# A change to a kernel

A Trainium2 kernel in raw Bass. Each change is traced through the code before it is run; then its result is given, and at the end why.

## The inputs

From the reference program:

~~~python
kernel_name = 'mk_seq_postln_d1_jaxref_r4_cb6094'
_drawn_inputs = setup_inputs
def setup_inputs(seed: int=0):
    np.random.seed(seed)
    _w = jnp.asarray
    def _L0_attn_setup():
        import jax, jax.numpy as jnp
        import numpy as np
        B, T, D = (4, 1024, 256)
        def _rmsnorm(y, w):
            return y * jax.lax.rsqrt(jnp.mean(y * y, axis=-1, keepdims=True) + 1e-06) * w
        key = jax.random.key(seed)
        ks = jax.random.split(key, 6)
        std = np.sqrt(2.0 / D).astype(np.float32)
        return {'x': jax.random.normal(ks[0], (B, T, D), dtype=jnp.float32), 'Wr': jax.random.normal(ks[1], (D, D), dtype=jnp.float32) * std, 'Wk': jax.random.normal(ks[2], (D, D), dtype=jnp.float32) * std, 'Wv': jax.random.normal(ks[3], (D, D), dtype=jnp.float32) * std, 'Wo': jax.random.normal(ks[4], (D, D), dtype=jnp.float32) * std, 'decay': jnp.ones((D,), dtype=jnp.float32) * 0.99, 'ln_w': jnp.ones((D,), dtype=jnp.float32)}
    _L0_attn_in = _L0_attn_setup()
    def _L0_ffn_setup():
        import jax, jax.numpy as jnp
        import numpy as np
        def _binarize(w):
            alpha = jax.lax.stop_gradient(jnp.mean(jnp.abs(w), axis=1, keepdims=True))
            bw = alpha * jnp.sign(w)
            return w + jax.lax.stop_gradient(bw - w)
        key = jax.random.key(seed)
        k1, k2, k3, k4, k5 = jax.random.split(key, 5)
        D, H = (256, 1024)
        x = jax.random.normal(k1, (64, 196, D), dtype=jnp.float32)
        w1 = jax.random.normal(k2, (H, D), dtype=jnp.float32) * 0.02
        b1 = jax.random.normal(k3, (H,), dtype=jnp.float32) * 0.02
        w2 = jax.random.normal(k4, (D, H), dtype=jnp.float32) * 0.02
        b2 = jax.random.normal(k5, (D,), dtype=jnp.float32) * 0.02
        return {'x': x, 'w1': w1, 'b1': b1, 'w2': w2, 'b2': b2}
    _L0_ffn_in = _L0_ffn_setup()
    _d = {'L0_attn_x': _L0_attn_in['x'], 'L0_attn_Wr': _L0_attn_in['Wr'], 'L0_attn_Wk': _L0_attn_in['Wk'], 'L0_attn_Wv': _L0_attn_in['Wv'], 'L0_attn_Wo': _L0_attn_in['Wo'], 'L0_attn_decay': _L0_attn_in['decay'], 'L0_attn_ln_w': _L0_attn_in['ln_w'], 'L0_ffn_w1': _L0_ffn_in['w1'], 'L0_ffn_b1': _L0_ffn_in['b1'], 'L0_ffn_w2': _L0_ffn_in['w2'], 'L0_ffn_b2': _L0_ffn_in['b2']}
    _x0 = _d['L0_attn_x']
    _d['L0_attn_x'] = jax.random.normal(jax.random.fold_in(jax.random.key(seed), 1), (8, 2048, 256), dtype=_x0.dtype)
    del _x0
    return _d
def setup_inputs(seed=0):
    import zlib
    import numpy as np
    out = dict(_drawn_inputs(seed))
    spreads = {'L0_attn_decay': (0.9900000095367432, 0.2), 'L0_attn_ln_w': (1.0, 0.2)}
    factors = {'L0_ffn_b1': 8.0, 'L0_ffn_b2': 2.923}
    for name, (base, spread) in spreads.items():
        noise = np.random.default_rng([zlib.crc32(name.encode()), seed]).standard_normal(out[name].shape)
        drawn = base * np.exp(spread * noise) if base else spread * noise
        out[name] = jnp.asarray(drawn.astype(out[name].dtype))
    for name, factor in factors.items():
        out[name] = (out[name] * factor).astype(out[name].dtype)
    return out
~~~

## The kernel

This version passes the check below. Parts that the changes do not touch are left out, as marked.

~~~python
import concourse.bass as bass
from concourse import mybir
from contextlib import ExitStack
P = 128
def postln_layer_kernel(nc, x, Wr, Wk, Wv, Wo, decay, ln_w, w1, b1, w2, b2, out):
    fp32, fp16, bf16 = mybir.dt.float32, mybir.dt.float16, mybir.dt.bfloat16
    ALU, ACT, AX = mybir.AluOpType, mybir.ActivationFunctionType, mybir.AxisListType
    B, T, D = x.shape
    H = w1.shape[0]
    CH = 512
    CPB = T // CH
    NCH = B * CPB
    TT = CH // P
    DC = D // P
    HC = H // P
# ... lines 16 to 22 left out
    CLIP_SCALE, LOG_CLIP = 1e-10, 23.025850929940457
    CLIP_DEC = 1e-7
    x_v = x.rearrange("b (c tt p) d -> (b c) p tt d", c=CPB, p=P)
    out_v = out.rearrange("b (c tt p) d -> (b c) p tt d", c=CPB, p=P)
    ctx = ExitStack()
    with ctx:
        def sb(name, shape, dt=fp32):
            return ctx.enter_context(nc.sbuf_tensor(name, shape, dt))
        def sem(name):
            return ctx.enter_context(nc.semaphore(name))
        ident = sb("ident", [P, P])
# ... lines 34 to 36 left out
        ones_16 = sb("ones_16", [P, P], bf16)
        proj_hi = sb("proj_hi", [P, 3, DC, D], fp16)
        proj_lo = sb("proj_lo", [P, 3, DC, D], fp16)
        wo_hi = sb("wo_hi", [P, DC, D], fp16)
        wo_lo = sb("wo_lo", [P, DC, D], fp16)
        wo_inv = sb("wo_inv", [P, 1])
# ... lines 43 to 49 stand in the diff
        fold = sb("fold", [P, TT, P // TT])
        quarter = sb("quarter", [P, TT, TT])
        y_part = sb("y_part", [P, TT, TT])
        ms_all = sb("ms_all", [P, TT, TT])
        x_sq = sb("x_sq", [P, TT, D], bf16)
        hid_scale = sb("hid_scale", [P, 1])
        decay_f = sb("decay_f", [P, DC, CH])
        clip_g = sb("clip_g", [P, DC, T])
        w_inv = sb("w_inv", [P, 3])
        proj_in = sb("proj_in", [P, 3, DC, D])
        wo_in = sb("wo_in", [P, DC, D])
        w1_in = sb("w1_in", [P, HC, D])
        w2_in = sb("w2_in", [P, DC, H])
# ... lines 63 to 70 stand in the diff
        lnw_scl = sb("lnw_scl", [P, DC])
        alpha1 = sb("alpha1", [P, HC])
        alpha2 = sb("alpha2", [P, DC])
        hid_bound = sb("hid_bound", [P, 2, HC])
        x_in = [sb(f"x_in{n}", [P, TT, D]) for n in range(CPB)]
        x_scl = sb("x_scl", [P, CPB, 5])
# ... lines 77 to 79 left out
        x_hi, x_lo = x_t[:, 0], x_t[:, 1]
        r_tanh = sb("r_tanh", [P, DC, CH])
        k_sb = sb("k_sb", [P, DC, CH])
        kvg = sb("kvg", [P, DC, CH])
        state = [sb(f"state{n}", [P, DC, CH]) for n in range(2)]
        y = sb("y", [P, DC, CH])
        y_hi = sb("y_hi", [P, DC, CH], fp16)
        y_lo = sb("y_lo", [P, DC, CH], fp16)
        bounds = sb("bounds", [P, DC + 1])
# ... lines 89 to 92 left out
        y_sq = sb("y_sq", [P, DC, CH])
        y_sqs = sb("y_sqs", [P, CH])
# ... lines 95 to 104 left out
        res = [sb(f"res{n}", [P, TT, D]) for n in range(CPB)]
        x1_st = sb("x1_st", [P, 2, TT, D], fp16)
        x1_t = sb("x1_t", [P, 2, TT, DC, P], fp16)
        x1_hi, x1_lo = x1_t[:, 0], x1_t[:, 1]
        hid = sb("hid", [P, HC, CH])
        hid_hi = sb("hid_hi", [P, HC, CH], fp16)
        hid_lo = sb("hid_lo", [P, HC, CH], fp16)
# ... lines 112 to 124 left out
        ps_o = ctx.enter_context(nc.psum_tensor("ps_o", [P, 2, CH], fp32))
        ps_f = ctx.enter_context(nc.psum_tensor("ps_f", [P, 2, CH], fp32))
        ps_r = ctx.enter_context(nc.psum_tensor("ps_r", [P, 3, CH], fp32))
        ps_s = ctx.enter_context(nc.psum_tensor("ps_s", [P, CH], fp32))
        f1_bank = [ps_f[:, 0, :], ps_f[:, 1, :], ps_r[:, 2, :]]
        NF = len(f1_bank)
        proj_bank = [ps_o[:, 0, :], ps_o[:, 1, :], ps_f[:, 0, :]]
# ... lines 132 to 148 stand in the diff
        s_sgn, s_sgn2, s_ready = sem("sgn_s"), sem("sgn2_s"), sem("weights_ready_s")
        s_w1T, s_w2T = sem("w1T_s"), sem("w2T_s")
        s_winv, s_wscl, s_proj_hi, s_alpha = sem("winv_s"), sem("wscl_s"), sem("proj_hi_s"), sem("alpha_s")
        s_clip, s_exp = sem("clip_s"), sem("exp_s")
        s_lnw, s_wo_hi = sem("lnw_s"), sem("wo_hi_s")
        s_passed = [sem("passed_pool_s"), sem("passed_dve_s")]
        s_x_in = [sem(f"x_in_s{n}") for n in range(CPB)]
        s_xscl, s_xun = sem("xscl_s"), sem("xun_s")
        s_xtmp = sem("xtmp_s")
        s_tx, s_xh, s_xl, s_xt = sem("tx_s"), sem("xh_s"), sem("xl_s"), sem("xt_s")
        s_proj, s_r, s_kg, s_kvg = sem("proj_s"), sem("r_s"), sem("kg_s"), sem("kvg_s")
        s_scan, s_y, s_ysq, s_ysqs = sem("scan_s"), sem("y_s"), sem("ysq_s"), sem("ysqs_s")
        s_yq, s_yq2, s_yscl, s_yinv2, s_yh, s_yl = (sem(n) for n in (
            "yq_s", "yq2_s", "yscl_s", "yinv2_s", "yh_s", "yl_s"))
        s_bounds, s_xbounds = sem("bounds_s"), sem("xbounds_s")
        s_sums, s_root = sem("sums_s"), sem("root_s")
        s_fold, s_ypart, s_msall = sem("fold_s"), sem("ypart_s"), sem("msall_s")
        s_o, s_ms, s_rms, s_u = sem("o_s"), sem("ms_s"), sem("rms_s"), sem("u_s")
        s_ust, s_umv, s_uve, s_urstd = sem("ust_s"), sem("umv_s"), sem("uve_s"), sem("urstd_s")
        s_x1, s_t1, s_x1h, s_x1l, s_x1t = sem("x1_s"), sem("t1_s"), sem("x1h_s"), sem("x1l_s"), sem("x1t_s")
        s_hh_odd = sem("hh_odd_s")
        s_issued = sem("issued_s")
        s_f1, s_gelu, s_hh, s_hl = sem("f1_s"), sem("gelu_s"), sem("hh_s"), sem("hl_s")
        s_f2, s_zmul, s_x1b, s_zadd = sem("f2_s"), sem("zmul_s"), sem("x1b_s"), sem("zadd_s")
        s_diag, s_arow = sem("diag_s"), sem("arow_s")
        s_hidden, s_hread, s_row = sem("hidden_s"), sem("hidden_read_s"), sem("alpha2_row_s")
        s_xsq, s_xroot = sem("xsq_s"), sem("xroot_s")
        s_zst, s_zmv, s_zve, s_zrstd, s_zout = sem("zst_s"), sem("zmv_s"), sem("zve_s"), sem("zrstd_s"), sem("zout_s")
        s_zlast = sem("zlast_s")
        s_uneg, s_ushift = sem("uneg_s"), sem("ushift_s")
        s_zneg, s_zshift = sem("zneg_s"), sem("zshift_s")
        s_stored = [sem(f"stored_s{n}") for n in range(CPB)]
        def stand_alone(eng):
            eng.sem_inc(s_passed[eng is nc.vector], 1)
        def steps_of(eng, prologue, step):
            prologue()
            with eng.Fori(0, B - 1) as b:
                for j in range(CPB):
                    step(b * CPB + j, b, j, NCH)
            for j in range(CPB):
                step((B - 1) * CPB + j, B - 1, j, CPB - j)
# ... lines 190 to 193 left out
        def tile_groups(left):
            n = HC // 2 if left > 2 else 1
            return [slice(h, h + n) for h in range(0, HC, n)]
        POOL_TILES = [[2, 3], [1, 3, 5, 6]]
        ACT_TILES = [[h for h in range(HC) if h not in tiles] for tiles in POOL_TILES]
        pairs = [slice(h, h + 2) for h in range(0, HC, 2)]
        block = ctx.enter_context(nc.Block())
        @block.sync
# ... lines 202 to 213 stand in the diff
            load(1, 0, 1)
            sp.dma_start(wo_in[:, :, :], Wo.rearrange("(c p) d -> p c d", p=P)).then_inc(s_wo_in, 16)
# ... lines 216 to 223 stand in the diff
            sp.wait_ge(s_sgn, 1)
            sp.dma_start(w1T[:, :, :, :].rearrange("p hc dc t -> p (hc dc) t"),
                         w1_sgn[:, :, :].rearrange("p hc d -> p (hc d)"), transpose=True).then_inc(s_w1T, 16)
            sp.wait_ge(s_sgn2, 1)
            sp.dma_start(w2T[:, :, :, :].rearrange("p dc hc t -> p (dc hc) t"),
                         w2_sgn[:, :, :].rearrange("p dc h -> p (dc h)"), transpose=True).then_inc(s_w2T, 16)
            def transpose(dst, src):
                return sp.dma_start(dst[:, :, :, :, :].rearrange("p s tt dc t -> p (s tt dc) t"),
                                    src[:, :, :, :].rearrange("p s tt d -> p (s tt d)"), transpose=True)
            def step(i, b, j, left):
                if left > 4:
                    sp.wait_ge(s_u, TT * i + TT)
                    load(i + 4, b + 1, j)
                if left > 2:
                    sp.wait_ge(s_x1l, i + 2)
                    sp.wait_ge(s_f1, HC * i + HC)
                    sp.sem_inc(s_issued, 1)
                    transpose(x1_t, x1_st).then_inc(s_x1t, 16)
                if left > 3:
                    sp.wait_ge(s_xl, i + 4)
                    sp.wait_ge(s_proj, 6 * i + 18)
                    sp.sem_inc(s_issued, 1)
                    transpose(x_t, x_st).then_inc(s_xt, 16)
                if left == 1:
                    for part in (slice(0, 2), slice(2, 3), slice(3, TT)):
                        if part.stop <= TT // 2:
                            sp.wait_ge(s_zout, TT * i + TT + part.stop)
                        else:
                            sp.wait_ge(s_zlast, part.stop - TT // 2)
                        sp.dma_start(out_v[i][:, part], res[j][:, part, :]).then_inc(s_stored[j], 16)
            steps_of(sp, lambda: None, step)
            for n in range(CPB):
                sp.wait_ge(s_stored[n], 16 + 16 * B + (32 if n == CPB - 1 else 0))
        @block.tensor
        def _(pe):
            def transposes(dst, src, c, tts=range(TT)):
                for tt in tts:
                    for dc in range(DC):
                        last = nc.tensor.transpose(banks(dst)[:, tt, dc * P:(dc + 1) * P],
                                                   src[:, tt, dc * P:(dc + 1) * P], ident[:, :])
                return last
            def TX(c, b, j, first=False, slot=0):
                if not first:
                    pe.wait_ge(s_kg, DC * c)
                    pe.wait_ge(s_kvg, DC * c)
                pe.wait_ge(s_x_in[j], 16 * b + 16)
                transposes(x_bank[slot][:, 0:DC, :], x_in[j], c).then_inc(s_tx, 1)
            def R(c, first, looped=True, ecs=range(DC), slot=0, ms=range(3)):
# ... lines 272 to 278 stand in the diff
                            pe.wait_ge(s_kg, DC * c + ec)
                        if m == 1 and (ec or slot):
                            pe.wait_ge(s_kvg, DC * c + ec)
                        if m == 2 and (ec or not first):
                            pe.wait_ge(s_r, DC * c + ec)
# ... lines 284 to 293 stand in the diff
                                n += 1
                        last.then_inc(s_proj, 1)
            def sum_rows(c):
                pe.wait_ge(s_ypart, c + 1)
                nc.tensor.matmul(ps_sums, fold[:, :, :].rearrange("p q t -> p (q t)"),
                                 y_part[:, :, :].rearrange("p tt q -> p (tt q)"), start=True,
                                 stop=True).then_inc(s_sums, 1)
            def O(c, k, last_chunk=False):
# ... lines 302 to 308 left out
                elif k == 1:
# ... lines 310 to 329 left out
            def T1(c, j, first):
                if not first:
                    pe.wait_ge(s_gelu, HC * c)
                for tt in range(TT):
                    pe.wait_ge(s_x1, TT * c + tt + 1)
                    last = transposes(ps_f[:, :, :], res[j], c, (tt,))
                last.then_inc(s_t1, 1)
            def F1(c, left, tiles=range(HC), moved=False, gates=2, sums_of=None):
                if moved:
                    pe.wait_ge(s_x1t, 16 * c + 16)
                pe.wait_ge(s_x1h, c + 1)
                pe.wait_ge(s_x1l, c + 1)
                for hc in tiles:
# ... lines 343 to 352 left out
                    for dc in range(DC):
                        for n, xx in enumerate((x1_hi, x1_lo)):
# ... lines 355 to 361 left out
            def idle_products(bank, n):
                for _ in range(n):
                    nc.tensor.transpose(bank[:, 0:P], ident[:, :], ident[:, :])
            def sum_xbound(c):
                pe.wait_ge(s_xsq, c + 1)
                nc.tensor.matmul(ps_bounds[:, DC:DC + 1], ones_16[:, :], bounds_16[:, DC:DC + 1], start=True,
                                 stop=True).then_inc(s_xbounds, 1)
            def sum_bounds(c, left):
                pe.wait_ge(s_ysq, 2 * c + 2)
                n = DC
                if left > 4:
                    pe.wait_ge(s_xsq, c + 3)
# ... lines 374 to 426 left out
            def proj_transposes(n):
                pe.wait_ge(s_proj_in[n], 16)
                for dc in range(DC):
                    for ec in range(DC):
                        last = nc.tensor.transpose(proj_bank[n][:, dc * D + ec * P:dc * D + (ec + 1) * P],
                                                   proj_in[:, n, ec, dc * P:(dc + 1) * P], ident[:, :])
                last.then_inc(s_setup_pe, 1)
            def wo_transposes():
                pe.wait_ge(s_wo_in, 16)
                for dc in range(DC):
                    for ec in range(DC):
                        last = nc.tensor.transpose(ps_f[:, 1, dc * D + ec * P:dc * D + (ec + 1) * P],
# ... lines 439 to 449 stand in the diff
                proj_transposes(1)
                pe.wait_ge(s_wscl, 1)
                sum_wmax(ps_wmax[:, 1:2], 1, 1, 2)
                proj_transposes(2)
                idle_products(ps_f[:, 1, :], TT)
                R(0, True, looped=False, ecs=(0,), ms=(0,))
                pe.wait_ge(s_wscl, 2)
                sum_wmax(ps_wmax[:, 2:3], 2, 1, 3)
                R(0, True, looped=False, ecs=(0,), ms=(1,))
                R(0, True, looped=False, ecs=(0,), ms=(2,))
# ... lines 460 to 464 left out
                R(0, True, looped=False, ecs=(1,))
                R(1, False, looped=False, ecs=(0,), slot=1)
                sum_bounds(0, NCH)
                pe.wait_ge(s_setup_v, 2)
                TX(2, 0, 2, True, slot=2)
                R(1, False, looped=False, ecs=(1,), slot=1)
                O(0, 0)
                R(2, False, looped=False, ecs=(0,), slot=2)
                idle_products(ps_f[:, 1, :], 6)
                R(2, False, looped=False, ecs=(1,), slot=2, ms=range(2))
                T1(0, 0, True)
                R(2, False, looped=False, ecs=(1,), slot=2, ms=(2,))
# ... lines 477 to 485 left out
                idle_products(ps_s, 8)
# ... lines 487 to 489 left out
            def step(i, b, j, left):
# ... lines 491 to 493 left out
                elif left > 1:
                    F2(i, left, [((0, 2), range(0, HC))] + odd[:1])
                    T1(i + 1, (j + 1) % CPB, False)
# ... lines 497 to 512 left out
                elif left > 1:
# ... lines 514 to 516 left out
        def _(act):
            def xh(c, j, slot=0):
                act.wait_ge(s_tx, c + 1)
                act.wait_ge(s_xscl, c + 1)
                nc.scalar.activation(flat(x_split[slot][0]), banks(x_bank[slot][:, 0:DC, :]), ACT.Copy,
                                     scale=x_scl[:, j, 0:1]).then_inc(s_xh, 1)
            def r_gates(c, j, ecs=range(DC)):
                act.wait_ge(s_xun, c + 1)
                for ec in ecs:
                    act.wait_ge(s_proj, 6 * c + 3 * ec + 3)
                    nc.scalar.activation(r_tanh[:, ec, :], ps_r[:, 2, :], ACT.Tanh,
                                         scale=x_scl[:, j, 4:5]).then_inc(s_r, 1)
            def ysq(c, ecs=range(DC), y=y):
                for ec in ecs:
                    act.wait_ge(s_y, 2 * c + ec + 1)
                    nc.scalar.activation(y_sq[:, ec, :], y[:, ec, :], ACT.Square,
                                         accum_out=bounds[:, ec:ec + 1]).then_inc(s_ysq, 1)
# ... lines 534 to 536 left out
            def xh_rows(c, j):
                act.wait_ge(s_xscl, c + 1)
                act.wait_ge(s_xt, 16 * c - 32)
                nc.scalar.activation(x_st[:, 0], x_in[j][:, :, :], ACT.Copy,
                                     scale=x_scl[:, j, 0:1]).then_inc(s_xh, 1)
            def x1h_rows(c, j):
                act.wait_ge(s_x1, TT * c + TT)
                act.wait_ge(s_x1t, 16 * c)
                nc.scalar.activation(x1_st[:, 0], res[j][:, :, :], ACT.Copy, scale=X1S).then_inc(s_x1h, 1)
            def x1h(c, nth):
                act.wait_ge(s_t1, nth)
                nc.scalar.activation(flat(x1_hi), banks(ps_f[:, :, :]), ACT.Copy, scale=X1S).then_inc(s_x1h, 1)
            def gelu(c, tiles=range(HC)):
                for hc in tiles:
                    act.wait_ge(s_f1, HC * c + hc + 1)
# ... lines 552 to 563 stand in the diff
            def norm1(c, b, j):
                act.wait_ge(s_ushift, c)
                act.wait_ge(s_stored[j], 16 * b + 16)
                for tt in range(TT):
                    nc.scalar.activation(res[j][:, tt, :], u[:, tt, :], ACT.Identity, bias=u_shift[:, tt:tt + 1],
                                         scale=u_rstd[:, tt:tt + 1]).then_inc(s_x1, 1)
            def store(c, j):
                act.wait_ge(s_zout, TT * c + 2 * TT)
                act.sem_inc(s_issued, 1)
                act.dma_start(out_v[c], res[j][:, :, :]).then_inc(s_stored[j], 16)
            def norm2(c, j, last=False):
                act.wait_ge(s_zshift, c + 1)
                for tt in range(TT // 2 if last else TT):
                    nc.scalar.activation(res[j][:, tt, :], res[j][:, tt, :], ACT.Identity,
                                         bias=z_shift[:, tt:tt + 1], scale=z_rstd[:, tt:tt + 1]).then_inc(s_zout, 1)
            def hh(c, part):
# ... lines 580 to 603 stand in the diff
            def wo_split_hi():
                act.wait_ge(s_setup_pe, 4)
                act.wait_ge(s_lnw, 1)
                for dc in range(DC):
                    nc.scalar.activation(wo_hi[:, dc, :], ps_f[:, 1, dc * D:(dc + 1) * D], ACT.Copy,
                                         scale=lnw_scl[:, dc:dc + 1]).then_inc(s_wo_hi, 1)
# ... lines 610 to 612 left out
            def alphas1():
                act.wait_ge(s_w1_in, 16)
                for hc in range(HC):
                    nc.scalar.activation(w1_in[:, hc, :], w1_in[:, hc, :], ACT.Abs,
                                         accum_out=alpha1[:, hc:hc + 1]).then_inc(s_alpha, 1)
            def alphas2():
                act.wait_ge(s_w2_in, 16)
                for dc in range(DC):
                    nc.scalar.activation(w2_in[:, dc, :], w2_in[:, dc, :], ACT.Abs,
                                         accum_out=alpha2[:, dc:dc + 1]).then_inc(s_alpha, 1)
            def take_alpha2_row():
                act.wait_ge(s_arow, 1)
# ... lines 625 to 633 stand in the diff
                xsq(1, 0, 1)
                r_gates(0, 0, (0,))
                clip_table(2)
                xh(1, 1, slot=1)
                signs(w1_in, w1_sgn, s_w1_in, s_sgn)
                xsq(2, 0, 2)
# ... lines 640 to 646 left out
                clip_table(3)
# ... lines 648 to 652 left out
                xsq(3, 0, 3, looped=True)
# ... lines 654 to 675 left out
            def second_part(i, b, j, left):
                hh(i, tile_groups(left)[1])
                r_gates(i + 2, (j + 2) % CPB, (0,))
                norm1(i + 1, b + (j + 1) // CPB, (j + 1) % CPB)
                x1h_rows(i + 1, (j + 1) % CPB)
                r_gates(i + 2, (j + 2) % CPB, (1,))
                if left > 3:
                    xh_rows(i + 3, (j + 3) % CPB)
            def step(i, b, j, left):
                if left > 2:
                    ysq(i + 2, (0,))
                    if left > 4:
                        xsq(i + 4, b + 1, j, looped=True)
                    ysq(i + 2, (1,))
                if left > 3:
# ... lines 691 to 695 left out
                    second_part(i + 1, b + (j + 1) // CPB, (j + 1) % CPB, left - 1)
                    norm2(i, j)
                elif left > 1:
# ... lines 699 to 702 left out
                    for part in tile_groups(left - 1):
                        if part.start > 3 or left == 2:
                            gelu(i + 1, range(part.start, part.stop))
                        if part.start in ACT_TILES[left == 2]:
                            hh(i + 1, part)
                if left == 3:
                    norm1(i + 2, b + (j + 2) // CPB, (j + 2) % CPB)
# ... lines 710 to 716 left out
        def _(dve):
            def xl(c, j, slot=0):
                dve.wait_ge(s_xh, c + 1)
                nc.vector.scalar_tensor_tensor(out=flat(x_split[slot][1]), in0=banks(x_bank[slot][:, 0:DC, :]),
                                               scalar=x_scl[:, j, 0:1], in1=flat(x_split[slot][0]), op0=ALU.mult,
                                               op1=ALU.subtract).then_inc(s_xl, 1)
# ... lines 723 to 735 left out
            def kvs(c, j, ec, between=None):
                dve.wait_ge(s_xun, c + 1)
                dve.wait_ge(s_proj, 6 * c + 3 * ec + 1)
                nc.vector.scalar_tensor_tensor(out=k_sb[:, ec, :], in0=ps_r[:, 0, :], scalar=x_scl[:, j, 2:3],
                                               in1=clip_g[:, ec, j * CH:(j + 1) * CH], op0=ALU.mult,
# ... lines 741 to 743 left out
                dve.wait_ge(s_proj, 6 * c + 3 * ec + 2)
                dve.wait_ge(s_kg, DC * c + ec + 1)
                nc.vector.scalar_tensor_tensor(out=kvg[:, ec, :], in0=ps_r[:, 1, :], scalar=x_scl[:, j, 3:4],
                                               in1=k_sb[:, ec, :], op0=ALU.mult,
                                               op1=ALU.mult).then_inc(s_kvg, 1)
            def scans(c, j, ec, y=y):
                dve.wait_ge(s_kvg, DC * c + ec + 1)
                dve.wait_ge(s_r, DC * c + ec + 1)
                first = state[(j + 1) % 2][:, ec, CH - 1:CH] if j % CPB else 0.0
                nc.vector.tensor_tensor_scan(state[j % 2][:, ec, :], decay_f[:, ec, :], kvg[:, ec, :], first,
                                             ALU.mult, ALU.add).then_inc(s_scan, 1)
                dve.wait_ge(s_scan, 2 * c + ec + 1)
                nc.vector.scalar_tensor_tensor(out=y[:, ec, :], in0=r_tanh[:, ec, :], scalar=1.0,
                                               in1=state[j % 2][:, ec, :], op0=ALU.add,
# ... lines 758 to 775 left out
            def residual1(c, j, src=o_tok, first=False):
                dve.wait_ge(s_rms, c + 1)
                if not first:
                    dve.wait_ge(s_x1, TT * c)
                for tt in range(TT):
                    if tt % 2 == 0:
                        dve.wait_ge(s_o, 2 * c + tt // 2 + 1)
                    nc.vector.scalar_tensor_tensor(out=u[:, tt, :], in0=src[:, tt, :], scalar=rms[:, tt:tt + 1],
                                                   in1=x_in[j][:, tt, :], op0=ALU.mult,
# ... lines 785 to 793 left out
            def norm1(c, b, j):
                dve.wait_ge(s_urstd, c + 1)
                dve.wait_ge(s_stored[j], 16 * b + 16)
# ... lines 797 to 799 left out
            def xl_rows(c, j):
                dve.wait_ge(s_xh, c + 1)
                nc.vector.scalar_tensor_tensor(out=x_st[:, 1], in0=x_in[j][:, :, :], scalar=x_scl[:, j, 0:1],
                                               in1=x_st[:, 0], op0=ALU.mult, op1=ALU.subtract).then_inc(s_xl, 1)
# ... lines 804 to 807 left out
            def x1l(c):
                dve.wait_ge(s_x1h, c + 1)
                nc.vector.scalar_tensor_tensor(out=flat(x1_lo), in0=banks(ps_f[:, :, :]), scalar=X1S,
                                               in1=flat(x1_hi), op0=ALU.mult,
                                               op1=ALU.subtract).then_inc(s_x1l, 1)
            def hl(c, part, tail=None, first=False):
                if first:
                    dve.wait_ge(s_hh, part.stop)
                elif tail is None:
                    dve.wait_ge(s_hh, HC * c + (HC // 2 if part.stop <= HC // 2 else HC))
                elif part.start in POOL_TILES[tail]:
                    dve.wait_ge(s_hh_odd,  len(POOL_TILES[0]) * tail + POOL_TILES[tail].index(part.start) + 1)
                else:
                    dve.wait_ge(s_hh, HC * (NCH - 2) + len(ACT_TILES[0]) * tail +
                                ACT_TILES[tail].index(part.start) + 1)
                nc.vector.scalar_tensor_tensor(out=hid_lo[:, part, :], in0=hid[:, part, :], scalar=hid_scale[:, :],
                                               in1=hid_hi[:, part, :], op0=ALU.mult,
                                               op1=ALU.subtract).then_inc(s_hl, part.stop - part.start)
# ... lines 826 to 830 left out
            def zadd(c, j):
                dve.wait_ge(s_zmul, 2 * c + 2)
                dve.wait_ge(s_x1b, 16 * c + 16)
                nc.vector.tensor_tensor(res[j][:, :, :], z_t[:, :, :], res[j][:, :, :], ALU.add).then_inc(s_zadd, 1)
            def z_last(c, j):
                dve.wait_ge(s_x1b, 16 * c + 16)
                dve.wait_ge(s_zneg, c)
                for tts in ((0, 1), (2,), (3,)):
# ... lines 839 to 842 left out
                    for tt in tts:
                        dve.wait_ge(s_zmul, 2 * c + tt + 1)
                        nc.vector.tensor_tensor(res[j][:, tt, :], z_t[:, tt, :], res[j][:, tt, :],
                                                ALU.add).then_inc(s_zadd, 1)
                    for tt in tts:
                        dve.wait_ge(s_zadd, c + tt + 2)
# ... lines 849 to 859 left out
            def zstats(c, j, apart=False):
                dve.wait_ge(s_zadd, c + 2)
# ... lines 862 to 869 left out
            chain = sem("dve_setup_chain")
# ... lines 871 to 875 left out
            def proj_maximum(n):
                dve.wait_ge(s_proj_in[n], 16)
                nc.vector.tensor_reduce(w_max[:, n:n + 1], proj_in[:, n], AX.XY, ALU.max,
                                        apply_absolute_value=True).then_inc(s_wmax, 1)
# ... lines 880 to 883 left out
            def proj_split_lo(n):
                dve.wait_ge(s_proj_hi, n + 1)
                nc.vector.scalar_tensor_tensor(out=proj_lo[:, n].rearrange("p c e -> p (c e)"), in0=proj_bank[n],
                                               scalar=w_scl[:, n:n + 1],
                                               in1=proj_hi[:, n].rearrange("p c e -> p (c e)"), op0=ALU.mult,
                                               op1=ALU.subtract).then_inc(s_setup_ev, 1)
            dve.wait_ge(s_ident, 1)
            nc.vector.tensor_reduce(quarters[:, :], ident[:, :].rearrange("p (q t) -> p q t", q=TT), AX.X,
                                    ALU.add).then_inc(s_fold, 1)
            dve.wait_ge(s_fold, 1)
            nc.vector.tensor_scalar(quarter[:, :, :], quarters[:, :].rearrange("p (o q) -> p o q", o=1).to_broadcast(
# ... lines 895 to 924 stand in the diff
                                        apply_absolute_value=True).then_inc(s_wmax, 1)
            def wo_scale():
                dve.wait_ge(s_wsum, 4)
                link(nc.vector.tensor_scalar_max(w_max[:, 3:5], ps_womax, TINY_ROOT))
                link(nc.vector.tensor_scalar(w_max[:, 3:4], w_max[:, 3:4], w_max[:, 4:5], 1.0 / TOP, ALU.mult,
# ... lines 930 to 932 left out
                nc.vector.tensor_scalar(lnw_scl[:, :], lnw_c[:, :], w_scl[:, 3:4], None, ALU.mult).then_inc(s_lnw, 1)
            def wo_split_lo():
                dve.wait_ge(s_wo_hi, DC)
                for dc in range(DC):
                    last = nc.vector.scalar_tensor_tensor(out=wo_lo[:, dc, :], in0=ps_f[:, 1, dc * D:(dc + 1) * D],
                                                          scalar=lnw_scl[:, dc:dc + 1], in1=wo_hi[:, dc, :],
                                                          op0=ALU.mult, op1=ALU.subtract)
# ... lines 940 to 946 stand in the diff
                nc.vector.tensor_reduce(w_max[:, 5:6], hid_bound[:, 1, :], AX.X, ALU.max).then_inc(s_wmax, 1)
                nc.vector.tensor_scalar_mul(f1_scale[:, :], alpha1[:, :], 1.0 / (D * X1S)).then_inc(s_ready, 1)
            def hidden_scale():
                dve.wait_ge(s_wsum, 5)
                nc.vector.tensor_scalar_max(w_max[:, 5:6], ps_wmax[:, 5:6], TINY).then_inc(s_hread, 1)
# ... lines 952 to 957 left out
            def prologue():
# ... lines 959 to 961 left out
                wo_maxima()
                scans(0, 0, 0)
                xl(1, 1, slot=1)
                kvs(0, 0, 1)
                wo_scale()
# ... lines 967 to 972 stand in the diff
                block_sums(0)
                yl(0)
                xl(2, 2, slot=2)
                mean_sq(0)
                kvs(1, 1, 1)
                residual1(0, 0, first=True)
# ... lines 979 to 991 left out
                hl(0, pairs[0], first=True)
# ... lines 993 to 996 left out
                hl(0, pairs[1], first=True)
                hl(0, pairs[2], first=True)
                x1l_rows(1, 1)
                hl(0, pairs[3], first=True)
                scans(2, 2, 1)
                dve.wait_ge(s_row, TT // 2)
            def first_part(i, b, j, left):
                parts = tile_groups(left)
                if left == 2:
                    for part in parts[:2]:
                        hl(i, part, 0)
                residual1(i + 1, (j + 1) % CPB, o_tok if left > 2 else o_last)
                if left > 2:
                    ustats(i + 1)
                    kvs(i + 2, (j + 2) % CPB, 0, between=lambda: hl(i, pairs[0]))
                    for part in pairs[1:]:
                        hl(i, part)
                    x1l_rows(i + 1, (j + 1) % CPB)
                    scans(i + 2, (j + 2) % CPB, 0)
                    kvs(i + 2, (j + 2) % CPB, 1)
                    scans(i + 2, (j + 2) % CPB, 1)
                else:
                    ustats(i + 1)
                    for part in parts[2:]:
                        hl(i, part, 0)
                    zstats(i - 1, (j - 1) % CPB)
                    x1l(i + 1)
            def step(i, b, j, left):
                if left > 3:
                    xl_rows(i + 3, (j + 3) % CPB)
# ... lines 1027 to 1041 left out
                elif left == 1:
                    z_last(i, j)
                    norm2_last_half(i, j)
                if left > 2:
                    first_part(i + 1, b + (j + 1) // CPB, (j + 1) % CPB, left - 1)
                if left == 2:
                    for part in tile_groups(left - 1):
                        hl(i + 1, part, 1)
            steps_of(dve, prologue, step)
        @block.gpsimd
        def _(pool):
# ... lines 1053 to 1061 left out
            def x1b(c, j):
                pool.wait_ge(s_x1l, c + 1)
                pool.wait_ge(s_zadd, c + 1)
                pool.sem_inc(s_issued, 1)
# ... lines 1066 to 1076 left out
            def diagonal():
                pool.wait_ge(s_hidden, 1)
                for dc in range(DC):
                    last = nc.gpsimd.tensor_scalar(diag[:, dc, :], ident[:, :], alpha2[:, dc:dc + 1], 1.0, ALU.mult,
# ... lines 1081 to 1100 left out
            def hh_odd(c, part):
                pool.wait_ge(s_gelu, HC * c + part.stop)
                nc.gpsimd.tensor_scalar(hid_hi[:, part, :], hid[:, part, :], hid_scale[:, :], 1.0, ALU.mult,
                                        ALU.mult).then_inc(s_hh_odd, 1)
            def root_z(c):
                pool.wait_ge(s_zmv, TT * c + TT)
                pool.wait_ge(s_zout, TT * c + TT)
# ... lines 1108 to 1115 left out
            def root_z_half(c, half):
                cols = slice(2 * half, 2 * half + 2)
                pool.wait_ge(s_zmv, TT * c + 2 * half + 2)
                pool.wait_ge(s_zout, TT * c + TT)
# ... lines 1120 to 1131 left out
            nc.gpsimd.memset(ident[:, :], 0.0).then_inc(s_zeroed, 1)
# ... lines 1133 to 1140 left out
            nc.gpsimd.affine_select(out=ident[:, :], in_=ident[:, :], compare_op=ALU.not_equal, fill=1.0, base=0,
                                    pattern=[[-1, P]], channel_multiplier=1).then_inc(s_ident, 1)
            nc.gpsimd.memset(log_clip[:, :], LOG_CLIP)
            nc.gpsimd.iota(steps[:, :], [[1, T]], base=0, channel_multiplier=0,
                           allow_small_or_imprecise_dtypes=True).then_inc(s_const, 1)
            pool.wait_ge(s_const, 1)
            pool.wait_ge(s_fold, 2)
# ... lines 1148 to 1154 stand in the diff
            unscales(0, 0)
            def prologue():
                scales(1, 1)
                unscales(1, 1)
                ysqs(0)
                y_scale(0)
# ... lines 1161 to 1172 left out
                pool.wait_ge(s_b2_in, 16)
                x1b(0, 0)
                root_u(1, True)
            def step(i, b, j, left):
                if left == 2:
                    x1b(i + 1, (j + 1) % CPB)
# ... lines 1179 to 1184 left out
                if left in (2, 3):
                    for h in POOL_TILES[left == 2]:
                        hh_odd(i + 1, slice(h, h + 1))
# ... lines 1188 to 1190 left out
                if left == 3:
                    root_u(i + 2, True)
                    x1b(i + 1, (j + 1) % CPB)
# ... lines 1194 to 1198 left out
                if left > 3:
                    root_u(i + 2, True)
                    x1b(i + 1, (j + 1) % CPB)
# ... lines 1202 to 1223 left out
~~~

## The check

Each version is built for the chip and then run in the instruction-level simulator with its race detector on. The run must end, and the outputs must be finite and agree with the reference within bounds. A version can fail by a data race, a semaphore race, a deadlock, NaN or inf, wrong values, a read of memory that it has not written, or a refusal by the build. The simulator fills memory that was never written with NaN and refuses most reads of bytes that still belong to an earlier tile.

## Change 1, to the kernel above

~~~diff
--- before.py
+++ after.py
@@ -43,7 +43,6 @@
         w1T = sb("w1T", [P, HC, DC, P], fp16)
         w2T = sb("w2T", [P, DC, HC, P], fp16)
         f1_scale = sb("f1_scale", [P, HC])
-        b1c = sb("b1c", [P, HC])
         b2_row = sb("b2_row", [P, TT, D])
         alpha2_row = sb("alpha2_row", [P, TT // 2, D])
         diag = sb("diag", [P, DC, P])
@@ -63,8 +62,11 @@
         w1_sgn = sb("w1_sgn", [P, HC, D], fp16)
         w2_sgn = sb("w2_sgn", [P, DC, H], fp16)
         steps = sb("steps", [P, T])
-        lnw_c = sb("lnw_c", [P, DC])
-        dec_c = sb("dec_c", [P, 3, DC])
+        rows = sb("rows", [2 * DC + HC, P])
+        rows_c = sb("rows_c", [P, 2 * DC + HC])
+        lnw_c = rows_c[:, DC:2 * DC]
+        b1c = rows_c[:, 2 * DC:2 * DC + HC]
+        dec_c = sb("dec_c", [P, 2, DC])
         log_clip = sb("log_clip", [P, 1])
         w_max = sb("w_max", [P, 6])
         w_scl = sb("w_scl", [P, 6])
@@ -132,17 +134,18 @@
         o_tok = ps_o[:, :, :].rearrange("p a (b d) -> p (a b) d", d=D)
         z_bank = [t[:, n, 0:D] for t in (ps_o, ps_r) for n in range(2)]
         o_last = ps_r[:, 0:2, :].rearrange("p a (b d) -> p (a b) d", d=D)
-        x_bank, x_split = [ps_r, ps_o, ps_f], [(x_hi, x_lo), (x1_hi, x1_lo), (x_hi, x_lo)]
+        x_bank, x_split = [ps_r[:, 1:3, :], ps_o, ps_f], [(x_hi, x_lo), (x1_hi, x1_lo), (x_hi, x_lo)]
         ps_sums = ps_s[:, 0:TT * TT]
         ps_bounds = ps_s[:, TT * TT:TT * TT + DC + 1]
         bounds_16 = bounds[:, :].bitcast(bf16)[:, 1::2]
         ps_wmax = ps_s[:, TT * TT + DC + 1:TT * TT + DC + 7]
+        ps_rows = ps_s[:, P // 2:P // 2 + 2 * DC + HC]
         ps_womax = ps_f[:, 0, 0:2]
         ps_arow = ps_s[:, CH - D:CH]
         w_max_16 = w_max[:, :].bitcast(bf16)[:, 1::2]
         s_proj_in = [sem(f"proj_in_s{n}") for n in range(3)]
         s_wo_in, s_w1_in, s_w2_in = (sem(n) for n in ("wo_in_s", "w1_in_s", "w2_in_s"))
-        s_decay_in, s_lnw_in, s_b1_in, s_b2_in = (sem(n) for n in ("decay_in_s", "lnw_in_s", "b1_in_s", "b2_in_s"))
+        s_rows_in, s_rows_t, s_rows, s_b2_in = (sem(n) for n in ("rows_in_s", "rows_t_s", "rows_s", "b2_in_s"))
         s_zeroed, s_ident, s_const = sem("zeroed_s"), sem("ident_s"), sem("const_s")
         s_wmax, s_wsum = sem("wmax_s"), sem("wsum_s")
         s_setup_pe, s_setup_ev, s_setup_v, s_setup_a = (sem(n) for n in ("setup_pe", "setup_ev", "setup_v", "setup_a"))
@@ -202,12 +205,6 @@
         def _(sp):
             def load(c, b, j):
                 sp.dma_start(x_in[j][:, :, :], x_v[c]).then_inc(s_x_in[j], 16)
-            for n in range(CPB):
-                sp.sem_inc(s_stored[n], 16)
-            sp.sem_inc(s_zout, TT)
-            sp.sem_inc(s_xt, 16)
-            sp.sem_inc(s_x1t, 16)
-            sp.sem_inc(s_zadd, 1)
             load(0, 0, 0)
             for n, w in enumerate((Wk, Wv, Wr)):
                 sp.dma_start(proj_in[:, n], w.rearrange("(c p) d -> p c d", p=P)).then_inc(s_proj_in[n], 16)
@@ -216,8 +213,12 @@
             sp.dma_start(w1_in[:, :, :], w1.rearrange("(c p) d -> p c d", p=P)).then_inc(s_w1_in, 16)
             sp.dma_start(w2_in[:, :, :], w2.rearrange("(c p) h -> p c h", p=P)).then_inc(s_w2_in, 16)
             load(2, 0, 2)
-            sp.dma_start(b1c[:, :], b1.rearrange("(c p) -> p c", p=P),
-                         allow_slow_non_contiguous=True).then_inc(s_b1_in, 16)
+            for n in range(CPB):
+                sp.sem_inc(s_stored[n], 16)
+            sp.sem_inc(s_zout, TT)
+            sp.sem_inc(s_xt, 16)
+            sp.sem_inc(s_x1t, 16)
+            sp.sem_inc(s_zadd, 1)
             sp.dma_start(b2_row[:, :, :], b2.rearrange("(o n d) -> o n d", o=1, n=1).to_broadcast(
                 [P, TT, D])).then_inc(s_b2_in, 16)
             load(3, 0, 3)
@@ -272,7 +273,8 @@
                 if looped:
                     pe.wait_ge(s_xt, 16 * c - 16)
                 pe.wait_ge(s_xh, c + 1)
-                pe.wait_ge(s_xl, c + 1)
+                if not first:
+                    pe.wait_ge(s_xl, c + 1)
                 for ec in ecs:
                     for m in ms:
                         if m == 0 and (ec or slot):
@@ -284,10 +286,16 @@
                         if m == 2 and not ec and looped:
                             pe.wait_ge(s_gelu, HC * c - 2 * HC + 6)
                         if first and not ec:
-                            pe.wait_ge(s_setup_ev, m + 1)
+                            pe.wait_ge(s_proj_hi, m + 1)
+                            if m:
+                                pe.wait_ge(s_xl, c + 1)
                         n = 0
                         for w, xx in ((proj_hi, x_split[slot][0]), (proj_hi, x_split[slot][1]),
                                       (proj_lo, x_split[slot][0])):
+                            if first and not ec and not m and n == DC:
+                                pe.wait_ge(s_xl, c + 1)
+                            if first and not ec and n == 2 * DC:
+                                pe.wait_ge(s_setup_ev, m + 1)
                             for dc in range(DC):
                                 last = nc.tensor.matmul(ps_r[:, m, :], w[:, m, dc, ec * P:(ec + 1) * P],
                                                         xx[:, :, dc, :], start=(n == 0), stop=(n == 3 * DC - 1))
@@ -439,11 +447,14 @@
                                                    wo_in[:, ec, dc * P:(dc + 1) * P], ident[:, :])
                 last.then_inc(s_setup_pe, 1)
             def prologue():
+                n = 2 * DC + HC
                 pe.wait_ge(s_ident, 1)
+                pe.wait_ge(s_rows_in, 48)
+                nc.tensor.transpose(ps_rows, rows[:, :], ident[0:n, 0:n]).then_inc(s_rows_t, 1)
                 pe.wait_ge(s_x_in[0], 16)
-                transposes(x_bank[0][:, 0:DC, :], x_in[0], 0, (0, 1))
+                transposes(x_bank[0][:, 0:DC, :], x_in[0], 0, (0, 1, 2))
                 sum_xbound(0)
-                transposes(x_bank[0][:, 0:DC, :], x_in[0], 0, (2, 3)).then_inc(s_tx, 1)
+                transposes(x_bank[0][:, 0:DC, :], x_in[0], 0, (3,)).then_inc(s_tx, 1)
                 proj_transposes(0)
                 pe.wait_ge(s_xtmp, 1)
                 sum_wmax(ps_wmax[:, 0:1], 0, 1, 1)
@@ -552,12 +563,12 @@
                     nc.scalar.activation(hid[:, hc, :], f1_bank[hc % NF], ACT.Gelu,
                                          bias=b1c[:, hc:hc + 1],
                                          scale=f1_scale[:, hc:hc + 1]).then_inc(s_gelu, 1)
-            def xsq(c, b, j, first=False, looped=False):
+            def xsq(c, b, j, looped=False):
                 act.wait_ge(s_x_in[j], 16 * b + 16)
                 if looped:
                     act.wait_ge(s_xbounds, 2)
                     act.wait_ge(s_bounds, c - 2)
-                elif not first:
+                else:
                     act.wait_ge(s_xbounds, c)
                 nc.scalar.activation(x_sq[:, :, :], x_in[j][:, :, :], ACT.Square,
                                      accum_out=bounds[:, DC:DC + 1]).then_inc(s_xsq, 1)
@@ -580,24 +591,22 @@
                 act.wait_ge(s_gelu, HC * c + part.stop)
                 nc.scalar.activation(hid_hi[:, part, :], hid[:, part, :], ACT.Copy,
                                      scale=hid_scale[:, :]).then_inc(s_hh, part.stop - part.start)
-            act.dma_start(dec_c[:, 0, :], decay.rearrange("(c p) -> p c", p=P),
-                          allow_slow_non_contiguous=True).then_inc(s_decay_in, 16)
-            act.dma_start(lnw_c[:, :], ln_w.rearrange("(c p) -> p c", p=P),
-                          allow_slow_non_contiguous=True).then_inc(s_lnw_in, 16)
-            act.wait_ge(s_decay_in, 16)
-            nc.scalar.activation(dec_c[:, 1, :], dec_c[:, 0, :], ACT.Sigmoid).then_inc(s_setup_a, 1)
+            for row, w in ((0, decay), (DC, ln_w), (2 * DC, b1)):
+                n = HC if row == 2 * DC else DC
+                act.dma_start(rows[row:row + n, :], w.rearrange("(c p) -> c p", p=P)).then_inc(s_rows_in, 16)
+            act.wait_ge(s_rows, 1)
+            nc.scalar.activation(dec_c[:, 0, :], rows_c[:, 0:DC], ACT.Sigmoid).then_inc(s_setup_a, 1)
             act.wait_ge(s_setup_v, 1)
-            nc.scalar.activation(dec_c[:, 2, :], dec_c[:, 1, :], ACT.Ln).then_inc(s_setup_a, 1)
+            nc.scalar.activation(dec_c[:, 1, :], dec_c[:, 0, :], ACT.Ln).then_inc(s_setup_a, 1)
             act.wait_ge(s_const, 1)
             nc.scalar.activation(warm[:, :], ones_col[:, :], ACT.Exp)
-            xsq(0, 0, 0, first=True)
             def proj_split_hi(n):
                 act.wait_ge(s_setup_pe, n + 1)
                 act.wait_ge(s_wscl, n + 1)
                 nc.scalar.activation(proj_hi[:, n].rearrange("p c e -> p (c e)"), proj_bank[n], ACT.Copy,
                                      scale=w_scl[:, n:n + 1]).then_inc(s_proj_hi, 1)
             def clip_table(n):
-                act.wait_ge(s_clip, DC)
+                act.wait_ge(s_clip, DC * n + DC)
                 for dc in range(DC):
                     part = clip_g[:, dc, n * CH:(n + 1) * CH]
                     nc.scalar.activation(part, part, ACT.Exp, bias=log_clip[:, :]).then_inc(s_exp, 1)
@@ -625,9 +634,9 @@
                 for n in range(TT // 2):
                     nc.scalar.activation(alpha2_row[:, n, :], ps_arow, ACT.Copy).then_inc(s_row, 1)
             def prologue():
-                clip_table(0)
                 xh(0, 0)
                 proj_split_hi(0)
+                clip_table(0)
                 proj_split_hi(1)
                 clip_table(1)
                 proj_split_hi(2)
@@ -895,30 +904,40 @@
                 [P, TT, TT]), 1.0 / D, None, ALU.mult)
             nc.vector.tensor_reduce(fold[:, 0, :], ident[:, :].rearrange("p (q t) -> p t q", q=TT), AX.X,
                                     ALU.add).then_inc(s_fold, 1)
-            dve.wait_ge(s_decay_in, 16)
+            def clip_logs(n):
+                dve.wait_ge(s_const, 1)
+                dve.wait_ge(s_setup_a, 2)
+                part = slice(n * CH, (n + 1) * CH)
+                for dc in range(DC):
+                    nc.vector.tensor_scalar(clip_g[:, dc, part], steps[:, part], dec_c[:, 1, dc:dc + 1], -LOG_CLIP,
+                                            ALU.mult, ALU.min).then_inc(s_clip, 1)
+            dve.wait_ge(s_rows_t, 1)
+            nc.vector.tensor_copy(rows_c[:, :], ps_rows).then_inc(s_rows, 1)
             dve.wait_ge(s_setup_a, 1)
-            nc.vector.tensor_scalar_max(dec_c[:, 1, :], dec_c[:, 1, :], CLIP_DEC).then_inc(s_setup_v, 1)
-            dve.wait_ge(s_const, 1)
-            dve.wait_ge(s_setup_a, 2)
-            for dc in range(DC):
-                nc.vector.tensor_scalar(clip_g[:, dc, :], steps[:, :], dec_c[:, 2, dc:dc + 1], -LOG_CLIP, ALU.mult,
-                                        ALU.min).then_inc(s_clip, 1)
+            nc.vector.tensor_scalar_max(dec_c[:, 0, :], dec_c[:, 0, :], CLIP_DEC).then_inc(s_setup_v, 1)
+            dve.wait_ge(s_x_in[0], 16)
+            nc.vector.scalar_tensor_tensor(out=x_sq[:, :, :], in0=x_in[0][:, :, :], scalar=1.0, in1=x_in[0][:, :, :],
+                                           op0=ALU.mult, op1=ALU.mult,
+                                           accum_out=bounds[:, DC:DC + 1]).then_inc(s_xsq, 1)
+            proj_maximum(0)
             take_xbound(0, 0)
-            proj_maximum(0)
+            clip_logs(0)
             proj_scale(0)
             proj_maximum(1)
             xl(0, 0)
             proj_scale(1)
             proj_split_lo(0)
             proj_maximum(2)
+            clip_logs(1)
             proj_split_lo(1)
             proj_scale(2)
             dve.wait_ge(s_wscl, 3)
             nc.vector.tensor_scalar_mul(w_inv[:, 2:3], w_inv[:, 2:3], 0.5).then_inc(s_winv, 1)
+            clip_logs(2)
             proj_split_lo(2)
             def wo_maxima():
                 dve.wait_ge(s_wo_in, 16)
-                dve.wait_ge(s_lnw_in, 16)
+                dve.wait_ge(s_rows, 1)
                 nc.vector.tensor_reduce(w_max[:, 3:4], wo_in[:, :, :], AX.XY, ALU.max,
                                         apply_absolute_value=True).then_inc(s_wmax, 1)
                 nc.vector.tensor_reduce(w_max[:, 4:5], lnw_c[:, :], AX.X, ALU.max,
@@ -940,7 +959,7 @@
                 last.then_inc(s_setup_v, 1)
             def hidden_bound():
                 dve.wait_ge(s_alpha, HC)
-                dve.wait_ge(s_b1_in, 16)
+                dve.wait_ge(s_rows, 1)
                 link(nc.vector.scalar_tensor_tensor(out=hid_bound[:, 0, :], in0=b1c[:, :], scalar=-1.0,
                                                     in1=b1c[:, :], op0=ALU.mult, op1=ALU.max))
                 link(nc.vector.tensor_tensor(hid_bound[:, 1, :], hid_bound[:, 0, :], alpha1[:, :], ALU.add))
@@ -967,6 +986,7 @@
                 scans(0, 0, 1)
                 wo_split_lo()
                 take_bounds(0, 2)
+                clip_logs(3)
                 dve.wait_ge(s_exp, 2 * DC)
                 kvs(1, 1, 0)
                 scans(1, 1, 0, y_second)
@@ -1148,7 +1168,7 @@
             nc.gpsimd.tensor_copy(fold[:, 1:TT, :], fold[:, 0:1, :].to_broadcast([P, TT - 1, P // TT]))
             pool.wait_ge(s_setup_v, 1)
             for dc in range(DC):
-                nc.gpsimd.tensor_scalar(decay_f[:, dc, :], steps[:, 0:CH], 0.0, dec_c[:, 1, dc:dc + 1],
+                nc.gpsimd.tensor_scalar(decay_f[:, dc, :], steps[:, 0:CH], 0.0, dec_c[:, 0, dc:dc + 1],
                                         ALU.mult, ALU.add)
             scales(0, 0)
             pool.wait_ge(s_winv, 1)
~~~

### Trace

1. The hunks in order.
- `b1c` loses its own tensor.
- New `rows` [12,128] and `rows_c` [128,12]; `lnw_c` = columns 2:4, `b1c` = columns 4:12; `dec_c` shrinks to two planes.
- `x_bank[0]` becomes `ps_r[:, 1:3, :]`; `ps_rows = ps_s[:, 64:76]`; semaphores `s_rows_in`, `s_rows_t`, `s_rows` replace three load semaphores.
- SP: the priming `sem_inc` lines move behind `load(2, 0, 2)`; the `b1c` DMA goes.
- `R`: for `first`, the waits on `s_xl` and `s_setup_ev` move between the matmul passes; `s_proj_hi` is added.
- PE prologue: transpose `rows` into `ps_rows`; x transposes split (0,1,2)/(3,).
- `xsq` loses `first`.
- ACT setup: three row DMAs, Sigmoid from `rows_c`, `clip_table` waits `DC*n+DC`.
- ACT prologue: `clip_table(0)` moves behind `proj_split_hi(0)`.
- DVE setup: `clip_logs(n)`, copy of `ps_rows`, first square on DVE, `wo_maxima` and `hidden_bound` wait `s_rows`.
- `clip_logs(3)` in the DVE prologue.
- Pool reads `dec_c[:, 0]`.

2. Loads into `rows`. decay fills partitions 0:2, ln_w 2:4, b1 4:12, each row 128 contiguous elements. All 12 partitions are written. Three DMAs share `s_rows_in`; the only wait is `pe.wait_ge(s_rows_in, 48)`, the full total, so no partial count can meet it. After the transpose `rows_c[p, c] = decay[c*128+p]`, the same layout as the old `"(c p) -> p c"`. Columns 2:4 are ln_w, 4:12 are b1.

3. The transpose. Input [12,128] fp32, identity `ident[0:12, 0:12]`, output [128,12] fp32 in `ps_s`, behind `s_ident` and `s_rows_in`. Both operands start at partition 0. Columns 64:76 against the other views: sums 0:16, bounds 16:19, wmax 19:25, arow 256:512. No overlap. `idle_products(ps_s, 8)` covers 0:128, but comes at the end of the prologue, after `R(0)`, which depends on DVE work behind the copy.

4. The bank of `ps_s`. DVE: `dve.wait_ge(s_rows_t, 1)`, then `tensor_copy(rows_c, ps_rows)` reads the bank. The next PE write into it is `sum_xbound(0)`, into column 18. The Trainium skill, PSUM — Partial Sum Buffer, states that disjoint columns of one bank and quadrant still collide. Is that write ordered after the copy? It waits `s_xsq >= 1`, now incremented by the DVE square, two compute instructions after the copy. Queue position is not relied on: between them stands `dve.wait_ge(s_setup_a, 1)`, Sigmoid increments that, and Sigmoid follows `act.wait_ge(s_rows, 1)`, the copy's completion. The chain is made of semaphores, and the conflict is closed.

5. Chain for `dec_c`. Sigmoid (ACT) writes plane 0, `s_setup_a`=1; DVE max in place, `s_setup_v`=1; Ln writes plane 1, `s_setup_a`=2. Pool reads plane 0 after `s_setup_v >= 1`, the clamped sigmoid as before. `clip_logs` reads plane 1 after `s_setup_a >= 2` and `steps` after `s_const`. No cycle: identity (Pool), transpose (PE), copy (DVE), Sigmoid (ACT), max (DVE), Ln (ACT). The DVE `s_fold` increments precede the copy and need only `s_ident`.

6. The DVE square. In0 and in1 are `x_in[0]` (SBUF, partition 0), out bf16 `x_sq`, `accum_out=bounds[:, 2:3]` fp32, after `s_x_in[0] >= 16`. It is the first writer of both. `op1=ALU.mult`: does the accumulator multiply instead of add? The Trainium skill does not say how the accumulator of this instruction combines; the printed line computes (x·1)·x with an fp32 accumulator output, in the place of Square with a sum. The value feeds only the fp16 scale of chunk 0, which `unscales` undoes. This remains the one uncertain point. `s_xsq` stays one increment per chunk. ACT `xsq(1)` waits `s_xbounds >= 1`, given by the matmul that waited `s_xsq >= 1` and read the column, so both overwrites are ordered and the second increment follows the first. The removed `xsq(0, first=True)` carried only the `s_x_in[0]` wait, which DVE now holds.

7. `x_bank[0]` in `ps_r` banks 1 and 2. `R(0)` m=0 writes bank 0, now free of x, so it need not wait for `xl`. Trip m=0, ec=0: waits `s_xh>=1`, `s_proj_hi>=1`; n=0,1 read `proj_hi`, `x_hi`. At n=2 (`n == DC`) it waits `s_xl>=1` before `x_lo`. At n=4 it waits `s_setup_ev>=1` before `proj_lo[0]`. m=1 writes bank 1, which holds x: waits `s_xl>=1` and `s_xh>=1`, so both readers are done; `s_proj_hi>=2`, at n=4 `s_setup_ev>=2`. m=2 likewise with 3. ec=1 follows waits already passed. ACT's `xh` and DVE's `xl` on those banks are ordered by `s_xh`. The view `ps_r[:, 1:3, :][:, 0:DC, :]` is two contiguous banks. `x_bank` slot 0 in later `TX` calls: the printed calls pass slot 2; lines 460–464, 477–485 and 497–512 are left out.

8. PSUM banks the old early wait protected. `s_setup_ev` covered DVE's read of `proj_bank` (`ps_o`, `ps_f[0]`). It is still waited inside each m group, so after m=2 all three reads are complete before the lines that reuse those banks. The `sum_wmax` calls keep their `s_wscl` waits; between them PE writes only `ps_r` and `ps_f[1]`.

9. Deadlock test of the new order. DVE: square, `proj_maximum(0)`, `take_xbound`, `clip_logs(0)`, `proj_scale(0)`, max(1), `xl`, scale(1), lo(0), max(2), `clip_logs(1)`, lo(1), scale(2), `clip_logs(2)`, lo(2). ACT: `xh`, hi(0), table(0) (`s_clip>=2`), hi(1), table(1) (4), hi(2), ..., table(2) (6), table(3) (8). `clip_logs` needs only setup counts. Scale(2) needs the third `sum_wmax`, behind `R` m=0, which needs lo(0), earlier on DVE. lo(1) needs hi(1), which needs `s_wscl>=2`, earlier. `clip_logs(3)` follows `take_bounds(0, 2)`, which needs ACT's `ysq(0)`. If that stood after `clip_table(3)` a cycle would form; lines 640–646, directly before `clip_table(3)`, are left out, and the printed lines show no cycle. `s_wmax` reaches 1 earlier than before, in the same counting order; `take_xbound` and `sum_wmax` bodies are left out.

10. `s_clip` counts: 2, 4, 6, 8, in DVE order 0,1,2,3, matching each table's wait. `s_exp` reaches 2 after table 0 and 4 after table 1, matching `dve.wait_ge(s_exp, 2 * DC)`. Each table rewrites only its own slice.

11. Moved primers. They still precede every SP step instruction and have no wait before them. Real increments of `s_xt` and `s_x1t` come from SP later. Those of `s_zadd`, `s_zout` and `s_stored` depend on the FFN, which needs `s_w1T`, issued by SP after the primers. A waiter at most waits longer.

12. Readers of `lnw_c` and `b1c`: `wo_maxima` and `hidden_bound` wait `s_rows`; `wo_scale` follows; ACT's gelu follows `act.wait_ge(s_rows, 1)`. SBUF growth is about half a KiB per partition.

13. Weighing. No printed line gives a race, a cycle or an unwritten read. The riskiest new access is DVE's read of `ps_rows` against `sum_xbound(0)` in the same bank, closed by `dve.wait_ge(s_setup_a, 1)` through `act.wait_ge(s_rows, 1)`. Residual risks are the accumulator of step 6 and the left-out lines. The version is expected to pass.

Verdict before the run: it passes the check (chance of passing: 70 in 100).

### Result

The version passed the check. It also gave the right result on a Trainium2 chip.

## Why change 1 passed

A near version failed with a data race:

~~~text
PsumBankConflict: PSUM bank conflict (core 0): Activation READ(ps_s) and the earlier DVE READ(ps_s) both use PSUM bank 7, partitions 0-31, and nothing orders them: the earlier instruction is DVE instruction #4 and engine Activation is only synchronized with DVE instructions through #0.
Prior Instruction I-2947 : DVE TensorCopy wait:S[rows_t_s]>=1 out=[dt.float32@rows_c_set:[[12, 128], [1, 12]]] in=[dt.float32@ps_s_set+64:[[512, 128], [1, 12]]]  update:S[rows_s]++1
Current Instruction I-2227 : ACT Activation wait:S[rows_t_s]>=1 out=[dt.float32@dec_c_set:[[4, 128], [1, 2]]] in=[dt.float32@ps_s_set+64:[[512, 128], [1, 2]], 0, 1, 0] func=ActivationFunctionType.Sigmoid  update:S[setup_a]++1
~~~

From that version to this one:

~~~diff
--- before.py
+++ after.py
@@ -595,6 +595,6 @@
                 n = HC if row == 2 * DC else DC
                 act.dma_start(rows[row:row + n, :], w.rearrange("(c p) -> c p", p=P)).then_inc(s_rows_in, 16)
-            act.wait_ge(s_rows_t, 1)
-            nc.scalar.activation(dec_c[:, 0, :], ps_rows[:, 0:DC], ACT.Sigmoid).then_inc(s_setup_a, 1)
+            act.wait_ge(s_rows, 1)
+            nc.scalar.activation(dec_c[:, 0, :], rows_c[:, 0:DC], ACT.Sigmoid).then_inc(s_setup_a, 1)
             act.wait_ge(s_setup_v, 1)
             nc.scalar.activation(dec_c[:, 1, :], dec_c[:, 0, :], ACT.Ln).then_inc(s_setup_a, 1)
~~~

The tightest place is the new traffic in `ps_s`, bank 7 in the message. The Trainium skill, PSUM — Partial Sum Buffer, states that two engines on one bank and quadrant collide, reads against reads and disjoint columns included. In the passing version only DVE reads `ps_rows`: `tensor_copy(rows_c[:, :], ps_rows)` increments `s_rows`, and ACT runs `act.wait_ge(s_rows, 1)` and takes Sigmoid from the SBUF tensor `rows_c`.

The near version had `act.wait_ge(s_rows_t, 1)` and read `ps_rows[:, 0:DC]`. I-2947 (DVE TensorCopy) and I-2227 (ACT Sigmoid) then both waited only for `rows_t_s >= 1`, both read `ps_s` from column 64, and nothing ordered them. Message and skill page agree, and by that page such a pair can return wrong data on a chip (no chip run of the near version is shown).

The same line also orders the next write into that bank. `sum_xbound(0)` writes column 18 after `s_xsq >= 1`, which the DVE square gives after `dve.wait_ge(s_setup_a, 1)`; Sigmoid gives that count after `s_rows >= 1`, the completion of the copy.

Elsewhere, `pe.wait_ge(s_rows_in, 48)` takes the full 3 × 16 of the row loads, `R` writes `ps_r` bank 1 only after `s_xh` and `s_xl`, and `clip_table(n)` waits for 2, 4, 6, 8 on `s_clip`.

The trace in hindsight. Steps 4 and 5 decided it: they followed the copy through `s_rows`, Sigmoid and `s_setup_a`, the chain that the near version broke, though the ACT and DVE read pair was never posed as a question. One statement is false: step 8 says that between the `sum_wmax` calls PE writes only `ps_r` and `ps_f[1]`, but `proj_transposes(1)` and `proj_transposes(2)` stand between them and write `ps_o[:, 1, :]` and `ps_f[:, 0, :]`. The change leaves those two calls as they were, so the verdict does not turn on it. The run settles the open doubts: the `accum_out` of the DVE square in step 6 gave results within bounds, on the chip too, and the possible cycle around `clip_logs(3)` in step 9 did not form. Step 6 guessed that `unscales` undoes the scale; its body is left out. Steps 3, 7, 8, 9 and 11 also rested partly on left-out lines.

To carry over. When a change stages small vectors through a shared PSUM bank, list every engine that reads or writes that bank and find a semaphore chain between each pair. Two readers that wait on the same producer semaphore are not ordered with each other.
